# A change to a kernel

A Trainium2 kernel in raw Bass for eight cores. Each change is traced through the code before it is run; then its result is given, and at the end why.

## The inputs

From the reference program:

~~~python
kernel_name = 'mk_sandwich_d1_jaxref_2048_1ad3da'
def setup_inputs(seed: int = 0):
    np.random.seed(seed)
    _w = jnp.asarray
    def _L0_attn_setup():
        import jax, jax.numpy as jnp
        import numpy as np
        HIDDEN_DIM = 2048
        NUM_HEADS = 16
        HEAD_DIM = HIDDEN_DIM // NUM_HEADS
        key = jax.random.key(seed)
        ks = jax.random.split(key, 5)
        B, S, D = (1, 2048, HIDDEN_DIM)
        scale = 1.0 / np.sqrt(D)
        return {'x': jax.random.normal(ks[0], (B, S, D), dtype=jnp.float32), 'w_q': jax.random.normal(ks[1], (D, D), dtype=jnp.float32) * scale, 'w_k': jax.random.normal(ks[2], (D, D), dtype=jnp.float32) * scale, 'w_v': jax.random.normal(ks[3], (D, D), dtype=jnp.float32) * scale, 'w_o': jax.random.normal(ks[4], (D, D), dtype=jnp.float32) * scale}
    _L0_attn_in = _L0_attn_setup()
    def _L0_ffn_setup():
        import jax, jax.numpy as jnp
        import numpy as np
        DIM_IN = 2048
        DIM_HIDDEN = 8192
        key = jax.random.key(seed)
        k_x, k_g, k_u, k_d = jax.random.split(key, 4)
        s_in = 1.0 / np.sqrt(DIM_IN)
        s_hid = 1.0 / np.sqrt(DIM_HIDDEN)
        x = jax.random.normal(k_x, (4, 2048, DIM_IN), dtype=jnp.float32)
        w_gate = jax.random.uniform(k_g, (DIM_HIDDEN, DIM_IN), jnp.float32, -s_in, s_in)
        w_up = jax.random.uniform(k_u, (DIM_HIDDEN, DIM_IN), jnp.float32, -s_in, s_in)
        w_down = jax.random.uniform(k_d, (DIM_IN, DIM_HIDDEN), jnp.float32, -s_hid, s_hid)
        return {'x': x, 'w_gate': w_gate, 'w_up': w_up, 'w_down': w_down}
    _L0_ffn_in = _L0_ffn_setup()
    _d = {
        "L0_attn_x": _L0_attn_in["x"],
        "L0_attn_w_q": _L0_attn_in["w_q"],
        "L0_attn_w_k": _L0_attn_in["w_k"],
        "L0_attn_w_v": _L0_attn_in["w_v"],
        "L0_attn_w_o": _L0_attn_in["w_o"],
        "L0_ffn_w_gate": _L0_ffn_in["w_gate"],
        "L0_ffn_w_up": _L0_ffn_in["w_up"],
        "L0_ffn_w_down": _L0_ffn_in["w_down"],
    }
    _x0 = _d["L0_attn_x"]
    _d["L0_attn_x"] = jax.random.normal(jax.random.fold_in(jax.random.key(seed), 1), (4, 2048, 2048), dtype=_x0.dtype)
    del _x0
    return _d
~~~

## The kernel

This version passes the check below.

~~~python
import contextlib
import numpy as np
import concourse.bass as bass
import concourse.mybir as mybir
from concourse.bass_utils import run_bass_kernel_spmd
F32 = mybir.dt.float32
BF16 = mybir.dt.bfloat16
U8 = mybir.dt.uint8
AF = mybir.ActivationFunctionType
ALU = mybir.AluOpType
D = 2048
S = 2048
NQ = 1024
H = 16
NKC = 16
NTC = 16
NQC = 8
NHC = 64
EPS = 1e-5
QK = float(np.float32(1.0) / np.float32(np.sqrt(128.0)))
SH = 3.0
LN1T_O = 0
VT_O = 65536
OT_O = 131072
W_O = 163840
R_O = W_O + 12288
C_O = R_O + 34816
class Ctr:
    __slots__ = ("s", "n")
    def __init__(self, s):
        self.s = s
        self.n = 0
class Buf:
    __slots__ = ("h", "wid")
    def __init__(self, h, wid):
        self.h = h
        self.wid = wid
    def __call__(self, off, *dims):
        return bass.AP(self.h, off, [[self.wid, 128]] + [list(d) for d in dims])
    def r(self, off, n):
        return bass.AP(self.h, off, [[self.wid, 128], [1, n]])
def build_nc():
    nc = bass.Bass("TRN2", target_bir_lowering=False)
    xb = nc.dram_tensor("xb", [S, D], F32, kind="ExternalInput").ap()
    wq = nc.dram_tensor("wq", [H, 128, D], F32, kind="ExternalInput").ap()
    wk = nc.dram_tensor("wk", [H, 128, D], F32, kind="ExternalInput").ap()
    wv = nc.dram_tensor("wv", [4, 4, 128, D], F32, kind="ExternalInput").ap()
    wo = nc.dram_tensor("wo", [NKC, 128, D], F32, kind="ExternalInput").ap()
    wg = nc.dram_tensor("wg", [NHC, 128, D], F32, kind="ExternalInput").ap()
    wu = nc.dram_tensor("wu", [NHC, 128, D], F32, kind="ExternalInput").ap()
    wd = nc.dram_tensor("wd", [4, 16, 128, D], F32, kind="ExternalInput").ap()
    idn = nc.dram_tensor("idn", [128, 128], F32, kind="ExternalInput").ap()
    x2s = nc.dram_tensor("x2s", [NQ, D], F32).ap()
    out = nc.dram_tensor("out", [NQ, D], F32, kind="ExternalOutput").ap()
    es = contextlib.ExitStack()
    def at(name, off, wid, dt):
        with contextlib.ExitStack() as st:
            if off:
                st.enter_context(nc.sbuf_tensor("pad_" + name, [128, off], U8))
            h = st.enter_context(nc.sbuf_tensor(name, [128, wid], dt))
        return Buf(h, wid)
    PS = Buf(es.enter_context(nc.psum_tensor("ps", [128, 4096], F32)), 4096)
    LN1T = at("ln1t", LN1T_O, 32768, BF16)
    VT = at("vt", VT_O, 32768, BF16)
    OT = at("ot", OT_O, 16384, BF16)
    XS = [at("xs%d" % i, o, 2048, F32) for i, o in enumerate(
        (OT_O, OT_O + 8192, OT_O + 16384, VT_O + 49152, VT_O + 57344))]
    XN = at("xn", OT_O + 24576, 4096, BF16)
    W = at("w", W_O, 6144, BF16)
    WV = at("wvs", R_O, 16384, BF16)
    KT = at("kt", R_O, 4096, BF16)
    QT = at("qt", R_O + 8192, 2048, BF16)
    PT = at("pt", R_O + 12288, 5120, BF16)
    TA = at("ta", R_O + 22528, 1024, BF16)
    TB = at("tb", R_O + 24576, 1024, BF16)
    RB = at("rb", R_O + 26624, 1024, BF16)
    REC = at("rec", R_O + 28672, 512, F32)
    PVC = at("pvc", R_O + 30720, 1024, F32)
    TC0 = at("tc0", OT_O + 30720, 1024, BF16)
    IDENT = at("ident", C_O, 128, BF16)
    ONES = at("ones", C_O + 256, 128, BF16)
    ST = at("st", C_O + 512, 48, F32)
    MV = at("mv", C_O + 704, 8, F32)
    SDV = at("sdv", C_O + 736, 8, F32)
    FS = at("fs", C_O + 768, 192, F32)
    KON = at("kon", C_O + 1536, 2, F32)
    WO = [at("wo0", VT_O, 8192, BF16), at("wo1", VT_O + 16384, 8192, BF16),
          at("wo2", VT_O + 32768, 8192, BF16)]
    WOL = [at("wo12", W_O + 8192, 2048, BF16), at("wo13", W_O, 2048, BF16),
           at("wo14", LN1T_O + 12288, 2048, BF16), at("wo15", W_O + 4096, 2048, BF16)]
    XR = at("xr", LN1T_O + 16384, 6144, F32)
    XN3 = at("xn3", LN1T_O + 40960, 6144, BF16)
    TT = at("tt", LN1T_O + 53248, 2048, F32)
    LN3T = at("ln3t", R_O, 16384, BF16)
    WE = [at("we%d" % i, W_O + 4096 * i, 2048, BF16) for i in range(3)]
    WE += [at("we%d" % (3 + i), OT_O + 4096 * i, 2048, BF16) for i in range(3)]
    WX = [at("wx%d" % i, LN1T_O + 4096 * i, 2048, BF16) for i in range(3)]
    SIL = at("sil", OT_O + 12288, 2048, F32)
    RING = at("ring", OT_O, 16384, BF16)
    GA = at("ga", VT_O, 32768, BF16)
    GB = at("gb", LN1T_O, 32768, BF16)
    FO = at("fo", R_O, 12288, BF16)
    X2 = [at("x2_0", R_O + 24576, 2048, F32), at("x2_1", W_O, 2048, F32)]
    X2 += [at("x2_%d" % (2 + i), VT_O + 8192 * i, 2048, F32) for i in range(6)]
    def G(hc, off, n):
        return GA.r(1024 * hc + off, n) if hc < 32 else GB.r(1024 * (hc - 32) + off, n)
    def C(name):
        return Ctr(es.enter_context(nc.semaphore(name)))
    ops = {"t": [], "v": [], "s": [], "g": [], "y": []}
    past = {}
    def op(e, f, ctr=None, k=1):
        if ctr is None:
            ops[e].append(f)
            return None
        ctr.n += k
        ops[e].append(lambda eng, f=f, s=ctr.s, k=k: f(eng).then_inc(s, k))
        return ctr, ctr.n
    def wt(e, *toks):
        for tok in toks:
            if tok is None:
                continue
            c, v = tok
            if past.get((e, c), 0) >= v:
                continue
            past[(e, c)] = v
            ops[e].append(lambda eng, s=c.s, v=v: eng.wait_ge(s, v))
    def dma(e, dst, src, ctr):
        return op(e, lambda eng: eng.dma_start(dst, src), ctr, 16)
    def mm(dst, lhsT, rhs, start, stop, ctr=None):
        return op("t", lambda e: e.matmul(dst, lhsT, rhs, start=start, stop=stop), ctr)
    def act(dst, src, fn, ctr, bias=0.0, scale=1.0):
        return op("s", lambda e: e.activation(dst, src, fn, bias=bias, scale=scale), ctr)
    def copy_s(dst, src, ctr):
        return op("s", lambda e: e.activation(dst, src, AF.Copy), ctr)
    def tadd(dst, a, b, ctr):
        def f(e):
            with nc.allow_low_precision("bf16 softmax denominator tree"):
                return e.tensor_tensor(dst, a, b, ALU.add)
        return op("v", f, ctr)
    dI = C("dI")
    vK = C("vK")
    k_ident = dma("g", IDENT.r(0, 128), idn[:, :], dI)
    op("v", lambda e: e.memset(ONES.r(0, 128), 1.0))
    op("v", lambda e: e.memset(KON.r(0, 1), EPS))
    k_const = op("v", lambda e: e.memset(KON.r(1, 1), -SH), vK)
    wt("s", k_const)
    EPSC = KON.r(0, 1)
    NEGSH = KON.r(1, 1)
    dX = [C("dX%d" % i) for i in range(5)]
    dWV = [[C("dWV%d%d" % (i, c)) for c in range(4)] for i in range(2)]
    dW = [C("dW%d" % i) for i in range(3)]
    vB = C("vB")
    vM = C("vM")
    sSD = C("sSD")
    vRS = C("vRS")
    vXN = C("vXN")
    tT = C("tT")
    sT = C("sT")
    tV = C("tV")
    sV = C("sV")
    tG = C("tG")
    x_in, aggr, xnorm, xt_pe, lnt = {}, {}, {}, {}, {}
    bank_free = {b: None for b in range(8)}
    def x_load(tc):
        if tc >= 5:
            wt("y", xnorm[tc - 5])
        x_in[tc] = dma("y", XS[tc % 5].r(0, 2048), xb[tc * 128:(tc + 1) * 128, :], dX[tc % 5])
    def row_aggr(p):
        wt("v", (vB, vB.n))
        return op("v", lambda e: e.bn_aggr(MV.r(p * 2, 2), ST.r(p * 24, 24)), vM)
    def row_rstd(p, tok):
        wt("s", tok)
        sd = act(SDV.r(p * 2, 1), MV.r(p * 2 + 1, 1), AF.Sqrt, sSD, bias=EPSC)
        wt("v", sd)
        rs = op("v", lambda e: e.reciprocal(SDV.r(p * 2 + 1, 1), SDV.r(p * 2, 1)), vRS)
        wt("v", rs)
        return rs
    def x_stats(tc):
        p, xs = tc % 2, XS[tc % 5]
        wt("v", x_in[tc], aggr.get(tc - 2))
        for c in range(4):
            op("v", lambda e, c=c: e.bn_stats(ST.r(p * 24 + c * 6, 6), xs.r(c * 512, 512)), vB)
        aggr[tc] = row_aggr(p)
    def x_norm(tc):
        p, xs = tc % 2, XS[tc % 5]
        row_rstd(p, aggr[tc])
        if tc >= 2:
            wt("v", xt_pe[tc - 2])
        xnorm[tc] = op("v", lambda e: e.tensor_scalar(
            XN.r(p * 2048, 2048), xs.r(0, 2048), MV.r(p * 2, 1), SDV.r(p * 2 + 1, 1),
            ALU.subtract, ALU.mult), vXN)
    def x_transpose(tc):
        if tc == 0:
            wt("t", k_ident)
        wt("t", xnorm[tc])
        for q in range(4):
            wt("t", bank_free[q])
            for i in range(4):
                kc = 4 * q + i
                tok = mm(PS.r(q * 512 + i * 128, 128), XN.r((tc % 2) * 2048 + kc * 128, 128),
                         IDENT.r(0, 128), True, True, tT if i == 3 else None)
            wt("s", tok)
            bank_free[q] = copy_s(LN1T(4 * q * 2048 + tc * 128, (2048, 4), (1, 128)),
                                  PS(q * 512, (128, 4), (1, 128)), sT)
        xt_pe[tc] = tok
        lnt[tc] = bank_free[3]
    wv_in = {}
    def wv_load(g, after=(None, None, None, None)):
        for c in range(4):
            if g >= 2:
                wt("g", v_pe[(NTC - 1, g - 2)])
            wt("g", after[c])
            wv_in[(g, c)] = dma("g", WV.r((g % 2) * 8192 + c * 2048, 2048), wv[g, c, :, :], dWV[g % 2][c])
    v_pe = {}
    v_sb = {}
    v_bank = {}
    def v_part(tc, g, c):
        if c == 0:
            v_bank[(tc, g)] = 4 + len(v_bank) % 4
            wt("t", lnt[tc], bank_free[v_bank[(tc, g)]])
        b = v_bank[(tc, g)]
        wt("t", wv_in[(g, c)])
        for kc in range(4 * c, 4 * c + 4):
            tok = mm(PS.r(b * 512, 512), LN1T.r(kc * 2048 + tc * 128, 128),
                     WV.r((g % 2) * 8192 + kc * 512, 512), kc == 0, kc == NKC - 1,
                     tV if kc == NKC - 1 else None)
        if c == 3:
            v_pe[(tc, g)] = tok
    def v_out(tc, g):
        b = v_bank[(tc, g)]
        wt("s", v_pe[(tc, g)])
        bank_free[b] = v_sb[g] = copy_s(VT.r(g * 8192 + tc * 512, 512), PS.r(b * 512, 512), sV)
    def v_proj(tc, g):
        for c in range(4):
            v_part(tc, g, c)
        v_out(tc, g)
    w_in = {}
    w_done = {}
    def w_load(m):
        wt("g", w_done.get(m - 3))
        src = wq if m % 2 == 0 else wk
        w_in[m] = dma("g", W.r((m % 3) * 2048, 2048), src[m // 2, :, :], dW[m % 3])
    def x_norm_behind(tc):
        if tc < NTC:
            x_stats(tc)
        x_norm(tc - 1)
        if tc + 4 < NTC:
            x_load(tc + 4)
    for tc in range(5):
        x_load(tc)
    wv_load(0)
    x_stats(0)
    for tc in range(4):
        x_norm_behind(tc + 1)
        x_transpose(tc)
        if tc:
            for t in range(tc):
                v_part(t, 0, tc - 1)
            for c in range(tc):
                v_part(tc, 0, c)
    for tc in (4, 5):
        x_norm_behind(tc + 1)
        x_transpose(tc)
        for t in (2 * tc - 8, 2 * tc - 7):
            v_part(t, 0, 3)
            v_out(t, 0)
    x_norm_behind(7)
    for k in range(4, NTC):
        if k + 2 < NTC:
            x_transpose(k + 2)
        v_proj(k, 0)
        if k + 4 <= NTC:
            x_norm_behind(k + 4)
    wv_load(1, [x_in[tc] for tc in (7, 9, 11, 13)])
    wt("g", x_in[NTC - 1])
    for m in range(3):
        w_load(m)
    for g in (1, 2, 3):
        if g >= 2:
            wv_load(g)
        for tc in range(NTC):
            v_proj(tc, g)
    sG = C("sG")
    tS = C("tS")
    sE = C("sE")
    tPV = C("tPV")
    sPV = C("sPV")
    vT = C("vT")
    vR = C("vR")
    tD = C("tD")
    vRec = C("vRec")
    vO = C("vO")
    tO = C("tO")
    dWO = [C("dWO%d" % i) for i in range(7)]
    k_sb, q_sb = {}, {}
    rot = [0]
    def next_bank():
        rot[0] += 1
        return 6 + (rot[0] - 1) % 2
    def proj_group(h, gi):
        b = next_bank()
        m = 2 * h if gi < 2 else 2 * h + 1
        t0 = 512 * gi if gi < 2 else 512 * (gi - 2)
        for kc in range(NKC):
            if kc == 0:
                wt("t", bank_free[b], w_in[m])
            last = kc == NKC - 1
            tok = mm(PS.r(b * 512, 512), W.r((m % 3) * 2048 + kc * 128, 128),
                     LN1T.r(kc * 2048 + t0, 512), kc == 0, last, tG if last else None)
            if last:
                w_done[m] = tok
                wt("s", tok)
                if gi < 2:
                    dst = QT.r((h % 2) * 1024 + t0, 512)
                else:
                    dst = KT.r((h % 2) * 2048 + t0, 512)
                bank_free[b] = copy_s(dst, PS.r(b * 512, 512), sG)
                if gi < 2:
                    q_sb[(h, gi)] = bank_free[b]
                else:
                    k_sb[(h, gi - 2)] = bank_free[b]
            yield
    exp_tok, pv_tok, tree_tok, sum_tok, pvc_tok, o_tok = {}, {}, {}, {}, {}, {}
    def scores(h, i):
        pr = i % 2
        if i == 0:
            wt("t", q_sb[(h, 0)], q_sb[(h, 1)])
            wt("t", bank_free[0], bank_free[1])
        if i == 1:
            wt("t", bank_free[2], bank_free[3])
        if i % 4 == 0:
            wt("t", k_sb[(h, i // 4)])
        n = 16 * h + i
        if n >= 2:
            wt("t", exp_tok[n - 2])
        for hf in range(2):
            tok = mm(PS.r(pr * 1024 + hf * 512, 512), KT.r((h % 2) * 2048 + i * 128, 128),
                     QT.r((h % 2) * 1024 + hf * 512, 512), True, True, tS if hf else None)
        wt("s", tok)
        if n >= 5:
            wt("s", pv_tok[n - 5], tree_tok[(n - 5) // 2])
        exp_tok[n] = act(PT.r((n % 5) * 1024, 1024), PS.r(pr * 1024, 1024), AF.Exp, sE,
                         bias=NEGSH, scale=QK)
        bank_free[2 * pr] = bank_free[2 * pr + 1] = exp_tok[n]
    def pv(h, i):
        n = 16 * h + i
        if i == 0:
            wt("t", v_sb[h // 4], bank_free[4], bank_free[5])
        wt("t", exp_tok[n])
        for hf in range(2):
            tok = mm(PS.r((4 + hf) * 512, 512), VT.r((h // 4) * 8192 + i * 512 + (h % 4) * 128, 128),
                     PT.r((n % 5) * 1024 + hf * 512, 512), i == 0, i == 15, tPV if hf else None)
        pv_tok[n] = tok
        if i == 15:
            wt("s", tok)
            if h >= 1:
                wt("s", o_tok[(h - 1, 1)])
            pvc_tok[h] = copy_s(PVC.r(0, 1024), PS.r(2048, 1024), sPV)
            bank_free[4] = bank_free[5] = pvc_tok[h]
    def tree(h, i):
        n = 16 * h + i
        r = i // 4
        dst = TA if i % 4 == 1 else TB
        wt("v", exp_tok[n], (vT, vT.n), (vR, vR.n))
        tree_tok[n // 2] = tadd(dst.r(0, 1024), PT.r(((n - 1) % 5) * 1024, 1024),
                                PT.r((n % 5) * 1024, 1024), vT)
        if i % 4 != 3:
            return
        wt("v", tree_tok[n // 2])
        part = tadd((TC0 if r == 0 else TA).r(0, 1024), TA.r(0, 1024), TB.r(0, 1024), vT)
        if r == 0:
            return
        wt("v", part)
        if r == 1 and h >= 1:
            wt("v", den_tok[(h - 1, 1)])
        sum_tok[h] = tadd(RB.r(0, 1024), (TC0 if r == 1 else RB).r(0, 1024), TA.r(0, 1024), vR)
    den_tok = {}
    def denominators(h, hf, b):
        wt("t", sum_tok[h], bank_free[b])
        den_tok[(h, hf)] = tok = mm(PS.r(b * 512, 512), ONES.r(0, 128), RB.r(hf * 512, 512), True, True, tD)
        wt("v", tok, (vO, vO.n))
        bank_free[b] = rec = op("v", lambda e: e.reciprocal(REC.r(0, 512), PS.r(b * 512, 512)), vRec)
        wt("v", rec, pvc_tok[h])
        o_tok[(h, hf)] = op("v", lambda e: e.tensor_tensor(
            OT.r(h * 1024 + hf * 512, 512), PVC.r(hf * 512, 512), REC.r(0, 512), ALU.mult), vO)
    wo_in = {}
    def wo_load(c, tok):
        wt("g", tok)
        wo_in[c] = dma("g", WO[c](0, (2048, 4), (1, 2048)),
                       bass.AP(wo.tensor, c * 4 * 128 * D, [[D, 128], [128 * D, 4], [1, D]]), dWO[c])
    def wo_last(kc, tok):
        wt("g", tok)
        wo_in[kc] = dma("g", WOL[kc - 12].r(0, 2048), wo[kc, :, :], dWO[kc - 9])
    def wo_at(kc, j):
        return WO[kc // 4].r((kc % 4) * 2048 + j * 512, 512) if kc < 12 else WOL[kc - 12].r(j * 512, 512)
    o_pe = {}
    def o_bank(n):
        if n in (6, 7):
            return n - 6
        return [6, 7, 2, 3, 4, 5][(n if n < 6 else n - 8) % 6]
    def oproj(n, kc):
        qc, j = n // 4, n % 4
        b = o_bank(n)
        if kc == 0:
            wt("t", bank_free[b])
        wt("t", wo_in[kc // 4 if kc < 12 else kc], o_tok[(kc, 0 if qc < 4 else 1)])
        tok = mm(PS.r(b * 512, 512), OT.r(kc * 1024 + qc * 128, 128),
                 wo_at(kc, j), kc == 0, kc == NKC - 1,
                 tO if kc == NKC - 1 else None)
        if kc == NKC - 1:
            o_pe[n] = tok
    for gi in range(4):
        for _ in proj_group(0, gi):
            pass
    w_load(3)
    def fill_of(h):
        for hh, gi in ((h, 4), (h, 5), (h + 1, 0), (h + 1, 1), (h + 1, 2), (h + 1, 3)):
            if hh == H:
                break
            yield from proj_group(hh, gi)
            if gi == 5 and h + 2 < H:
                w_load(2 * h + 4)
            if gi == 1 and h + 2 < H:
                w_load(2 * h + 5)
            if gi == 5 and h == H - 2:
                wo_last(12, w_done[2 * h + 1])
            if gi == 1 and h == H - 2:
                wo_last(13, w_done[2 * h + 2])
            if gi == 5 and h == H - 1:
                wo_last(14, w_done[2 * h + 1])
                wo_last(15, w_done[2 * h + 1])
        if h == H - 1:
            for n in (0, 1):
                for kc in range(14):
                    oproj(n, kc)
                    yield
    FILL = [6, 5, 5, 6, 5, 5, 8, 8, 6, 5, 5, 6, 5, 5, 8, 8]
    LASTFILL = [6, 5, 5, 6, 5, 5, 3, 3, 3, 3, 3, 3, 3, 3, 2, 2]
    for h in range(H):
        fills = FILL if h < H - 1 else LASTFILL
        fill = fill_of(h)
        for i in range(16):
            scores(h, i)
            if h >= 1 and i in (3, 6):
                denominators(h - 1, 0 if i == 3 else 1, next_bank())
            for _ in range(fills[i]):
                next(fill, None)
            if i >= 2:
                pv(h, i - 2)
            elif h >= 1:
                pv(h - 1, 14 + i)
            if i % 2:
                tree(h, i)
            if i == 1 and h in (4, 8, 12):
                wo_load(h // 4 - 1, pv_tok[16 * h - 1])
        next(fill, None)
    oproj(0, 14)
    pv(H - 1, 14)
    oproj(1, 14)
    pv(H - 1, 15)
    for n in (2, 3):
        for kc in range(15):
            oproj(n, kc)
        denominators(H - 1, n - 2, n - 2)
    for kc in range(15):
        oproj(4, kc)
    dXR = [C("dXR%d" % i) for i in range(3)]
    dXS = [C("dXS%d" % i) for i in range(3)]
    vP = C("vP")
    sTT = C("sTT")
    vAd = C("vAd")
    vN3 = C("vN3")
    tT3 = C("tT3")
    sT3 = C("sT3")
    dWE = [C("dWE%d" % i) for i in range(9)]
    xr_in, x2_st, n3_tok, t3_pe, add_tok = {}, {}, {}, {}, {}
    ln3 = {}
    def xr_load(qc):
        sl = qc % 3
        if qc >= 3:
            wt("y", x2_st[qc - 3], n3_tok[qc - 3])
        else:
            wt("y", w_done[2 * H - 1])
        xr_in[qc] = dma("y", XR.r(sl * 2048, 2048), xb[qc * 128:(qc + 1) * 128, :], dXR[sl])
    def o_stats(n):
        b = o_bank(n)
        wt("v", o_pe[n])
        op("v", lambda e: e.bn_stats(ST.r((n % 4) * 6, 6), PS.r(b * 512, 512)), vB)
    def o_chain(qc):
        sl, p = qc % 3, qc % 2
        rs = row_rstd(0, row_aggr(0))
        nm = op("v", lambda e: e.tensor_scalar(MV.r(4, 1), MV.r(0, 1), SDV.r(1, 1), -1.0, ALU.mult, ALU.mult), vP)
        wt("s", nm)
        tt = {}
        for j in ((2, 3, 0, 1) if qc == 1 else range(4)):
            n = 4 * qc + j
            wt("s", add_tok.get((qc - 1, j)))
            b = o_bank(n)
            tt[j] = act(TT.r(j * 512, 512), PS.r(b * 512, 512), AF.Identity, sTT,
                          bias=MV.r(4, 1), scale=SDV.r(1, 1))
            bank_free[b] = tt[j]
        wt("v", xr_in[qc])
        def add(j):
            wt("v", tt[j])
            o = sl * 2048 + j * 512
            add_tok[(qc, j)] = op("v", lambda e: e.tensor_tensor(
                XR.r(o, 512), XR.r(o, 512), TT.r(j * 512, 512), ALU.add), vAd)
        def stats(j):
            wt("v", add_tok[(qc, j)])
            op("v", lambda e: e.bn_stats(ST.r(24 + j * 6, 6), XR.r(sl * 2048 + j * 512, 512)), vB)
        add(0)
        add(1)
        stats(0)
        add(2)
        stats(1)
        add(3)
        stats(2)
        stats(3)
        wt("y", add_tok[(qc, 3)])
        x2_st[qc] = dma("y", x2s[qc * 128:(qc + 1) * 128, :], XR.r(sl * 2048, 2048), dXS[sl])
    def o_norm(qc):
        sl = qc % 3
        row_rstd(1, row_aggr(1))
        if qc >= 3:
            wt("v", t3_pe[qc - 3])
        n3_tok[qc] = op("v", lambda e: e.tensor_scalar(
            XN3.r(sl * 2048, 2048), XR.r(sl * 2048, 2048), MV.r(2, 1), SDV.r(3, 1),
            ALU.subtract, ALU.mult), vN3)
        if qc + 3 < NQC:
            xr_load(qc + 3)
    def t3(qc, q):
        b = q % 2
        wt("t", n3_tok[qc], bank_free[b])
        for i in range(4):
            kc = 4 * q + i
            tok = mm(PS.r(b * 512 + i * 128, 128), XN3.r((qc % 3) * 2048 + kc * 128, 128),
                     IDENT.r(0, 128), True, True, tT3 if i == 3 else None)
        t3_pe[qc] = tok
        wt("s", tok)
        bank_free[b] = copy_s(LN3T(4 * q * 1024 + qc * 128, (1024, 4), (1, 128)),
                              PS(b * 512, (128, 4), (1, 128)), sT3)
        ln3[qc] = bank_free[b]
    we_in, we_done = {}, {}
    def we_buf(m):
        return WX[m] if m < 3 else WE[m % 6]
    def we_load(m, tok=None):
        wt("g", tok, we_done.get(m - 6) if m >= 9 else None)
        src = wg if m % 2 == 0 else wu
        we_in[m] = dma("g", we_buf(m).r(0, 2048), src[m // 2, :, :], dWE[m if m < 3 else 3 + m % 6])
    for qc in range(3):
        xr_load(qc)
    for m in range(3):
        we_load(m, w_done[2 * H - 1])
    for n in range(5):
        oproj(n, 15)
        o_stats(n)
        if n == 3:
            o_chain(0)
    t3_at = [(qc, q) for qc in range(NQC) for q in range(4)]
    for n in range(5, 4 * NQC):
        qc, j = n // 4, n % 4
        if n >= 10:
            t3(*t3_at.pop(0))
        for kc in range(NKC):
            oproj(n, kc)
        o_stats(n)
        if j == 1:
            o_norm(qc - 1)
        if j == 3:
            o_chain(qc)
    o_norm(NQC - 1)
    for m in range(3, 9):
        we_load(m, o_pe[4 * NQC - 1])
    tE = C("tE")
    sS = C("sS")
    vG = C("vG")
    e_n = [0]
    sil_free = {}
    e_pe = [None]
    def eproj(hc, kind, hf, banks):
        m = 2 * hc + kind
        b = banks[e_n[0] % len(banks)]
        e_n[0] += 1
        wt("t", we_in[m], bank_free[b], ln3[4 * hf + 3])
        for kc in range(NKC):
            last = kc == NKC - 1
            tok = mm(PS.r(b * 512, 512), we_buf(m).r(kc * 128, 128),
                     LN3T.r(kc * 1024 + hf * 512, 512), kc == 0, last, tE if last else None)
        we_done[m] = e_pe[0] = tok
        return b, tok
    def gated(hc, hf, gb, ub):
        sl = (2 * hc + hf) % 4
        wt("s", gb[1], sil_free.get(sl))
        bank_free[gb[0]] = sil = act(SIL.r(sl * 512, 512), PS.r(gb[0] * 512, 512), AF.Silu, sS)
        wt("v", ub[1], sil)
        bank_free[ub[0]] = sil_free[sl] = op("v", lambda e: e.tensor_tensor(
            G(hc, hf * 512, 512), SIL.r(sl * 512, 512), PS.r(ub[0] * 512, 512), ALU.mult), vG)
        return sil_free[sl]
    B6 = [6, 7, 2, 3, 4, 5]
    B8 = [0, 1, 2, 3, 4, 5, 6, 7]
    for hf in range(2):
        for hc in range(4):
            if hf == 0 and hc:
                t3(*t3_at.pop(0))
            gb = eproj(hc, 0, hf, B6)
            if hf == 0 and t3_at:
                t3(*t3_at.pop(0))
            ub = eproj(hc, 1, hf, B6)
            if hf == 0 and t3_at and hc < 3:
                t3(*t3_at.pop(0))
            gated(hc, hf, gb, ub)
    for m in range(9, 14):
        we_load(m)
    e_n[0] = 0
    for hc in range(4, NHC):
        if hc == 32:
            for qc in range(NQC):
                wt("v", x2_st[qc])
        gbs = [eproj(hc, 0, hf, B8) for hf in range(2)]
        ubs = [eproj(hc, 1, hf, B8) for hf in range(2)]
        for hf in range(2):
            g_tok = gated(hc, hf, gbs[hf], ubs[hf])
        for m in (2 * hc + 6, 2 * hc + 7):
            if m < 2 * NHC:
                we_load(m)
    dRG = [C("dRG%d" % i) for i in range(8)]
    dX2s = [C("dY%d" % i) for i in range(NQC)]
    dO = [C("dO%d" % i) for i in range(NQC)]
    tF = C("tF")
    tFq = C("tFq")
    sF = C("sF")
    vF = C("vF")
    sX = C("sX")
    vY = C("vY")
    SLOT = [5, 6, 7, 0, 1, 2, 3, 4]
    ring_in, ring_done = {}, {}
    def ring_load(n):
        if n < 3:
            wt("g", o_pe[4 * NQC - 1])
        elif n < 8:
            wt("g", e_pe[0], g_tok)
        else:
            wt("g", ring_done[n - 8])
        ring_in[n] = dma("g", RING.r(SLOT[n % 8] * 2048, 2048), wd[n // 16, n % 16, :, :], dRG[n % 8])
    def x2_load(qc, tok):
        wt("y", tok, x2_st[qc])
        return dma("y", X2[qc].r(0, 2048), x2s[qc * 128:(qc + 1) * 128, :], dX2s[qc])
    for n in range(8):
        ring_load(n)
    x2_in = {0: x2_load(0, e_pe[0]), 1: x2_load(1, e_pe[0])}
    def fmm(j, n, i, qc, ctr=None):
        hc = 4 * (n % 16) + i
        return mm(PS.r(qc * 512, 512), G(hc, qc * 128, 128), RING.r(SLOT[n % 8] * 2048 + i * 512, 512),
                  hc == 0, hc == NHC - 1, ctr)
    late = [b for pair in (gbs, ubs) for b, _ in pair]
    early = [b for b in range(8) if b not in late] + late
    for j in range(4):
        X = 2 if j < 3 else 7
        for q in range(16 - X):
            n = 16 * j + q
            wt("t", ring_in[n])
            for i in range(4):
                for qc in (early if j == q == i == 0 else range(NQC)):
                    if q == 0 and i == 0:
                        wt("t", bank_free[qc])
                    tok = fmm(j, n, i, qc, tFq if (i == 3 and qc == NQC - 1) else None)
            ring_done[n] = tok
            if n + 8 < 64:
                ring_load(n + 8)
            if j == 3 and q == 8:
                wt("y", ring_in[63])
                for qc in range(2, NQC):
                    x2_in[qc] = x2_load(qc, ring_done[16 * j + 5])
        if j == 0:
            wt("t", g_tok)
        for q in range(16 - X, 16):
            wt("t", ring_in[16 * j + q])
        for qc in range(NQC):
            for q in range(16 - X, 16):
                n = 16 * j + q
                for i in range(4):
                    end = q == 15 and i == 3
                    tok = fmm(j, n, i, qc, tF if end else (tFq if qc == NQC - 1 and i == 3 else None))
                if qc == NQC - 1:
                    ring_done[n] = tok
            done = tok
            wt("v", done)
            st = op("v", lambda e, qc=qc, j=j: e.bn_stats(FS.r(qc * 24 + j * 6, 6), PS.r(qc * 512, 512)), vB)
            if j < 3:
                wt("s", st)
                bank_free[qc] = copy_s(FO.r(qc * 1536 + j * 512, 512), PS.r(qc * 512, 512), sF)
                continue
            p = qc % 2
            wt("v", st)
            ag = op("v", lambda e, qc=qc, p=p: e.bn_aggr(MV.r(p * 2, 2), FS.r(qc * 24, 24)), vM)
            row_rstd(p, ag)
            nm = op("v", lambda e, p=p: e.tensor_scalar(
                MV.r(4 + p, 1), MV.r(p * 2, 1), SDV.r(p * 2 + 1, 1), -1.0, ALU.mult, ALU.mult), vP)
            wt("s", nm, x2_in[qc])
            hi = act(X2[qc].r(1024, 1024), X2[qc].r(1024, 1024), AF.Identity, sX, bias=MV.r(4 + p, 1))
            wt("v", (sF, sF.n), x2_in[qc])
            def scaled(o, w, src, p=p, qc=qc):
                return op("v", lambda e: e.scalar_tensor_tensor(
                    X2[qc].r(o, w), src, SDV.r(p * 2 + 1, 1), X2[qc].r(o, w), ALU.mult, ALU.add), vY)
            lo = scaled(0, 1024, FO.r(qc * 1536, 1024))
            wt("s", lo)
            lo = act(X2[qc].r(0, 1024), X2[qc].r(0, 1024), AF.Identity, sX, bias=MV.r(4 + p, 1))
            wt("v", hi)
            scaled(1024, 512, FO.r(qc * 1536 + 1024, 512))
            hi = scaled(1536, 512, PS.r(qc * 512, 512))
            for o, tok in ((0, lo), (1024, hi)):
                wt("y", tok)
                dma("y", out[qc * 128:(qc + 1) * 128, o:o + 1024], X2[qc].r(o, 1024), dO[qc])
        if j < 3:
            for n in (16 * j + 14, 16 * j + 15):
                ring_load(n + 8)
    for qc in range(NQC):
        wt("y", (dO[qc], 32))
    with nc.Block() as block:
        @block.tensor
        def _(eng):
            for f in ops["t"]:
                f(eng)
        @block.vector
        def _(eng):
            for f in ops["v"]:
                f(eng)
        @block.scalar
        def _(eng):
            for f in ops["s"]:
                f(eng)
        @block.gpsimd
        def _(eng):
            for f in ops["g"]:
                f(eng)
        @block.sync
        def _(eng):
            for f in ops["y"]:
                f(eng)
    es.close()
    return nc
_NC_CACHE = [None]
def _layouts(w_q, w_k, w_v, w_o, w_gate, w_up, w_down):
    def rows(wm, n):
        return np.ascontiguousarray(wm.reshape(n, 128, NKC, 128).transpose(0, 3, 2, 1)).reshape(n, 128, D)
    wv_t = np.ascontiguousarray(
        w_v.reshape(4, 512, 4, 4, 128).transpose(0, 2, 4, 3, 1)).reshape(4, 4, 128, D)
    wo_t = np.ascontiguousarray(w_o.reshape(D, NKC, 128).transpose(1, 2, 0))
    wd_t = np.ascontiguousarray(
        w_down.reshape(4, 512, 16, 4, 128).transpose(0, 2, 4, 3, 1)).reshape(4, 16, 128, D)
    return rows(w_q, H), rows(w_k, H), wv_t, wo_t, rows(w_gate, NHC), rows(w_up, NHC), wd_t
def kernel(L0_attn_x, L0_attn_w_q, L0_attn_w_k, L0_attn_w_v, L0_attn_w_o,
           L0_ffn_w_gate, L0_ffn_w_up, L0_ffn_w_down):
    x = np.asarray(L0_attn_x, dtype=np.float32)
    wq_t, wk_t, wv_t, wo_t, wg_t, wu_t, wd_t = _layouts(
        np.asarray(L0_attn_w_q, np.float32), np.asarray(L0_attn_w_k, np.float32),
        np.asarray(L0_attn_w_v, np.float32), np.asarray(L0_attn_w_o, np.float32),
        np.asarray(L0_ffn_w_gate, np.float32), np.asarray(L0_ffn_w_up, np.float32),
        np.asarray(L0_ffn_w_down, np.float32))
    if _NC_CACHE[0] is None:
        _NC_CACHE[0] = build_nc()
    nc = _NC_CACHE[0]
    shared = {"wq": wq_t, "wk": wk_t, "wv": wv_t, "wo": wo_t, "wg": wg_t, "wu": wu_t, "wd": wd_t,
              "idn": np.eye(128, dtype=np.float32)}
    in_maps = []
    for core in range(8):
        b, half = core // 2, core % 2
        own = x[b, half * NQ:(half + 1) * NQ, :]
        oth = x[b, (1 - half) * NQ:(2 - half) * NQ, :]
        m = dict(shared)
        m["xb"] = np.ascontiguousarray(np.concatenate([own, oth], axis=0))
        in_maps.append(m)
    res = run_bass_kernel_spmd(nc, in_maps, core_ids=list(range(8)))
    full = np.empty((4, S, D), np.float32)
    for core in range(8):
        b, half = core // 2, core % 2
        full[b, half * NQ:(half + 1) * NQ, :] = res.results[core]["out"]
    return full
~~~

## The check

Each version is built for the chip and then run in the instruction-level simulator with its race detector on. The run must end, and the outputs must be finite and agree with the reference within bounds. A version can fail by a data race, a semaphore race, a deadlock, NaN or inf, wrong values, a read of memory that it has not written, or a refusal by the build. The simulator fills memory that was never written with NaN and refuses most reads of bytes that still belong to an earlier tile.

## Change 1, to the kernel above

~~~diff
--- before.py
+++ after.py
@@ -83,7 +83,7 @@
     MV = at("mv", C_O + 704, 8, F32)
     SDV = at("sdv", C_O + 736, 8, F32)
     FS = at("fs", C_O + 768, 192, F32)
-    KON = at("kon", C_O + 1536, 2, F32)
+    KON = at("kon", C_O + 1536, 3, F32)
     WO = [at("wo0", VT_O, 8192, BF16), at("wo1", VT_O + 16384, 8192, BF16),
           at("wo2", VT_O + 32768, 8192, BF16)]
     WOL = [at("wo12", W_O + 8192, 2048, BF16), at("wo13", W_O, 2048, BF16),
@@ -145,6 +145,7 @@
     k_const = op("v", lambda e: e.memset(KON.r(1, 1), -SH), vK)
     wt("s", k_const)
     EPSC = KON.r(0, 1)
+    op("s", lambda e: e.activation(KON.r(2, 1), EPSC, AF.Sqrt))
     NEGSH = KON.r(1, 1)
     dX = [C("dX%d" % i) for i in range(5)]
     dWV = [[C("dWV%d%d" % (i, c)) for c in range(4)] for i in range(2)]
@@ -248,7 +249,7 @@
             x_load(tc + 4)
     for tc in range(5):
         x_load(tc)
-    wv_load(0)
+    wv_load(0, [x_in[tc] for tc in range(4)])
     x_stats(0)
     for tc in range(4):
         x_norm_behind(tc + 1)
@@ -268,9 +269,9 @@
     for k in range(4, NTC):
         if k + 2 < NTC:
             x_transpose(k + 2)
-        v_proj(k, 0)
         if k + 4 <= NTC:
             x_norm_behind(k + 4)
+        v_proj(k, 0)
     wv_load(1, [x_in[tc] for tc in (7, 9, 11, 13)])
     wt("g", x_in[NTC - 1])
     for m in range(3):
@@ -559,7 +560,7 @@
     t3_at = [(qc, q) for qc in range(NQC) for q in range(4)]
     for n in range(5, 4 * NQC):
         qc, j = n // 4, n % 4
-        if n >= 10:
+        if n >= 11:
             t3(*t3_at.pop(0))
         for kc in range(NKC):
             oproj(n, kc)
@@ -568,7 +569,6 @@
             o_norm(qc - 1)
         if j == 3:
             o_chain(qc)
-    o_norm(NQC - 1)
     for m in range(3, 9):
         we_load(m, o_pe[4 * NQC - 1])
     tE = C("tE")
@@ -600,7 +600,7 @@
     B8 = [0, 1, 2, 3, 4, 5, 6, 7]
     for hf in range(2):
         for hc in range(4):
-            if hf == 0 and hc:
+            if hf == 0 and hc < 3:
                 t3(*t3_at.pop(0))
             gb = eproj(hc, 0, hf, B6)
             if hf == 0 and t3_at:
@@ -608,6 +608,8 @@
             ub = eproj(hc, 1, hf, B6)
             if hf == 0 and t3_at and hc < 3:
                 t3(*t3_at.pop(0))
+            if hf == 0 and hc == 0:
+                o_norm(NQC - 1)
             gated(hc, hf, gb, ub)
     for m in range(9, 14):
         we_load(m)
~~~

### Trace

1. The hunks, in order.
 - `KON` grows from 2 to 3 F32.
 - A ScalarE Sqrt writes `KON.r(2, 1)` from `EPSC`, with no increment.
 - `wv_load(0)` gains gpsimd waits on `x_in[0..3]` (dX0..dX3).
 - `x_norm_behind(k + 4)` moves ahead of `v_proj(k, 0)`.
 - The `t3` threshold goes from n >= 10 to n >= 11.
 - `o_norm(NQC - 1)` leaves the end of the projection loop and enters the gate/up loop at hf=0, hc=0.
 - The first `t3` of each gate/up trip is gated by `hc < 3` instead of `hc`.

2. KON space: C_O = 163840+12288+34816 = 210944. KON starts at 212480 and ends at 212492, below about 208 KiB. FS ends at C_O+1536, exactly where KON begins. No overlap.

3. Is the Sqrt's source ready? `wt("s", k_const)` comes first. k_const is the increment of the second KON memset, which follows the EPS memset on VectorE, a strict FIFO according to the Trainium skill's TensorE page. Sqrt(1e-5) is finite, and nobody reads or overwrites column 2. ScalarE may read and write SBUF. Closed.

4. Can the gpsimd waits block or race? x_load(0..3) sit on sync with no waits and each raises its own dX by 16. The increment to 32 on dX0 comes from x_load(5), which waits for xnorm[0], itself after dX0 reached 16. So >=16 means the first load alone. The identity DMA precedes these waits on gpsimd. Closed.

5. The swap: `x_norm_behind` emits only on v, s and y, while `v_proj` emits only on t and s. Only the ScalarE order changes: sqrt(k+3) now precedes the V copy of k. At k=4, sqrt(7) waits aggr[7], made by the earlier x_stats(7). x_norm(7) waits xt_pe[5], already issued. At k=12, x_norm(15) waits xt_pe[13]. No wait of the moved `x_norm_behind` points at the delayed copy; tV, sV, vM and sSD are separate counters. Closed.

6. Moved o_norm(7): it waits t3_pe[4], whose last entry (4,3) has index 19 and is popped at n=30. In the main loop o_norm(qc) is at n=4qc+5, and t3(qc,0) now at n=4qc+11, after it. t3_pe[qc-3] completes at n=4qc+2, before it. t3 uses banks 0 and 1; B6 leaves them out. o_norm(7) comes before any t3(7,·), as step 7 shows.

7. How many transposes are popped? `t3_at` has 32 entries. n = 11..31 pops 21, indices 0..20, leaving 11: (5,1) to (7,3). Before the change 22 were popped, leaving 10, consumed as 2+3+3+2.
 - hc=0: first, middle and third: (5,1),(5,2),(5,3); then o_norm(7).
 - hc=1: (6,0),(6,1),(6,2).
 - hc=2: (6,3),(7,0),(7,1).
 - hc=3: the first is barred by `hc < 3`, the middle pops (7,2), the third is barred by `hc < 3`.
 
 Total 3+3+3+1 = 10. Entry (7,3) stays in the list, and no later code pops it.

8. Does a wait notice? `ln3[7]` is set by t3(7,2), so `ln3[4 * hf + 3]` for hf=1 is a valid token and is met. No hang. Every hf=1 projection then reads `LN3T.r(kc * 1024 + hf * 512, 512)`. For kc=12..15, its last 128 columns (tokens 896..1023) were to be written by t3(7,3).

9. What lies there? The byte offsets from R_O are kc*2048+1792, 256 bytes each:
 - kc=12: 26368..26624, the tail of TB.
 - kc=13: 28416..28672, the tail of RB.
 - kc=14: 30464..30720, the tail of REC (F32).
 - kc=15: 32512..32768, inside PVC (F32).

 All were written in attention, so this is no uninitialised read. Is it a race? o_tok[(15,1)] follows the reciprocal and pvc_tok[15], and TensorE waited on it in oproj. The old writers are ordered before the reads.

10. Are the stale bytes harmless finite numbers? PVC and REC are F32 read as BF16. Each even column takes the low 16 bits of a fp32 value, effectively arbitrary exponent bits. PVC gives 64 such halves on each of 128 partitions, 8192 patterns; about one in 256 has exponent 255 (about 32 NaN or inf), and many others are near 1e38. They stream as moving data through the gate and up matmuls, contaminating whole token columns. NaN and inf reach PSUM, Silu, the product, the down projection and then `out`.

11. Weighing: steps 2 to 6 close. The missing transpose of step 7 occurs on every schedule. It has no synchronisation symptom; the reinterpretation of fp32 halves makes non-finite values the expected first sign, with finite wrong values second. The forecast is a failure by NaN or inf.

Verdict before the run: it produces NaN or inf (chance of passing: 2 in 100).

### Result

The version read memory that it had not written, or went out of bounds.

~~~text
RuntimeError: Attempt to read data for sbuf tensor ln3t (id: 80) accessed memory that's potentially conflicting with
  - tb (line 60, 
~~~

## Trying a fix

Step 7 found it: (7,3) is never popped. The message's `ln3t` (id 80) read meets `tb` at step 9's kc=12 bytes, 26368..26624. Line 60 is the `sbuf_tensor` line inside `at`; the message is cut there.

~~~diff
--- before.py
+++ after.py
@@ -601,5 +601,5 @@
     for hf in range(2):
         for hc in range(4):
-            if hf == 0 and hc < 3:
+            if hf == 0:
                 t3(*t3_at.pop(0))
             gb = eproj(hc, 0, hf, B6)
~~~

Eleven entries remain after the projection loop. The trips now pop 3+3+3+2 = 11, so hc=3 takes (7,2) and (7,3), and `ln3[7]` becomes the token of the last copy before any hf=1 projection. (7,0) is still popped at hc=2, after the moved `o_norm(7)`. The remaining risk is a second fault in the moved norm or the early Sqrt hidden behind this one; their waits recount correctly. Chance of passing: 95 in 100.

The patched version passed the check.

The run confirms that the extra pop is enough and that the moved `o_norm(7)` and the early Sqrt hide no second fault the check can see; the patched version was not run on a chip. The patch cures the fault by issuing the missing transpose. It adds no wait beyond those that `t3` itself emits, and gives up none of the hunks except the bar at hc = 3. They passed together, so no hunk is proven alone.

## Why change 1 failed

The rule is in the stated check: most reads of bytes that still belong to an earlier tile are refused, and this matmul's read was. Before the change the projection loop popped 22 entries, and the leading pop was barred at hc = 0 instead, so 2 + 3 + 3 + 2 = 10 emptied the list. By the code, a chip would be harmed too: the matmuls would consume attention leftovers in place of normalised activations (not run).

The trace in hindsight. The forecast was wrong about the first symptom, though the trace had found the fault. Step 7 decided it with its count of 10 pops for 11 entries, and step 9 placed the first stale range.

Step 9's "so this is no uninitialised read" does not clear the access: the `LN3T` bytes were never written under that name, and the check refuses most reads of bytes left by another tensor. Step 11's "the expected first sign" for NaN or inf is false: the read itself was refused first.

The result settles what the checker does with the stale bytes, and the patched version shows that the missing pop was the only fault the check could find. The NaN estimate in step 10 stays not run.

To carry over. When a change shifts pops of a shared work list between loops, count the pops against the list's length. If one is missing, check whether its bytes last belonged to another tensor before predicting what the values do.
